# A change to a kernel

A Trainium2 kernel in Tile for eight cores. Each change is traced through the code before it is run; then its result is given, and at the end why.

## The inputs

From the reference program:

~~~python
kernel_name = 'mk_early_fusion_d1_tok_img2048_r4_8fb439'
~~~

The reference program's inputs, by name, type and shape, before any split over the cores:

~~~text
x: bfloat16 [8, 256, 64, 2]
txt: bfloat16 [8, 77, 512]
L0_tok_log_dt: bfloat16 [256]
L0_tok_B_ri: bfloat16 [256, 64, 2]
L0_tok_inv_A_real: bfloat16 [256, 64]
L0_tok_A_imag: bfloat16 [256, 64]
L0_attn_w_qkv: bfloat16 [512, 1536]
L0_attn_w_out: bfloat16 [512, 512]
L0_attn_decay_param: bfloat16 [16]
L0_ffn_w1: bfloat16 [2048, 512]
L0_ffn_b1: bfloat16 [2048]
L0_ffn_gamma: bfloat16 [2048]
L0_ffn_beta: bfloat16 [2048]
L0_ffn_w2: bfloat16 [512, 2048]
L0_ffn_b2: bfloat16 [512]
~~~

## The kernel

This version passes the check below.

~~~python
from concourse import mybir
from concourse.masks import make_identity
ALL = ("core_a", "core_b", "hbm")
F32 = mybir.dt.float32
BF = mybir.dt.bfloat16
H16 = mybir.dt.float16
ACT = mybir.ActivationFunctionType
OP = mybir.AluOpType
AX = mybir.AxisListType
ENG = mybir.EngineType
GROUPS = [list(range(8))]
LN2 = 0.6931471805599453
TILES = ((0, 128), (128, 128), (256, 77))
def input_shard_spec():
    return {
        "x": (None, ALL, None, None),
        "txt": (ALL, None, None),
        "L0_tok_log_dt": (ALL,),
        "L0_tok_B_ri": (ALL, None, None),
        "L0_tok_inv_A_real": (ALL, None),
        "L0_tok_A_imag": (ALL, None),
        "L0_ffn_w1": (ALL, None),
        "L0_ffn_w2": (None, ALL),
    }
def bc(ap, axis, n):
    v = ap.unsqueeze(axis)
    shape = list(v.shape)
    shape[axis] = n
    return v.broadcast_to(shape)
def kernel(tc, ins, outs):
    nc = tc.nc
    with tc.manual_schedule(engines={ENG.PE, ENG.Activation, ENG.DVE, ENG.SP}):
        body(tc, nc, ins, outs[0])
def body(tc, nc, ins, out):
    V, S, P, T = nc.vector, nc.scalar, nc.gpsimd, nc.tensor
    sb_cm = tc.sbuf_pool(name="sb", bufs=1)
    sb = sb_cm.__enter__()
    ps_cm = tc.psum_pool(name="ps", bufs=2)
    ps = ps_cm.__enter__()
    def bank(tag, shape, dt=F32, name="b"):
        return ps.tile(shape, dt, name=name, tag=tag, bufs=1 if tag in "oj" else 2)
    fp_cm = tc.sbuf_pool(name="fp", bufs=1)
    fp = fp_cm.__enter__()
    s1_cm = tc.sbuf_pool(name="s1", bufs=1)
    s1 = s1_cm.__enter__()
    pA = s1.tile([16, 2, 64], BF, name="pA")
    pL = s1.tile([16, 2], BF, name="pL")
    pI = s1.tile([16, 2, 64], BF, name="pI")
    pB = s1.tile([16, 2, 64, 2], BF, name="pB")
    xin = s1.tile([128, 2, 64, 2], BF, name="xin")
    S.dma_start(out=pL[:], in_=ins["L0_tok_log_dt"].rearrange("(h g) -> h g", g=2))
    nc.sync.dma_start(out=pA[:], in_=ins["L0_tok_inv_A_real"].rearrange("(h g) n -> h g n", g=2))
    S.dma_start(out=pI[:], in_=ins["L0_tok_A_imag"].rearrange("(h g) n -> h g n", g=2))
    nc.sync.dma_start(out=pB[:], in_=ins["L0_tok_B_ri"].rearrange("(h g) n r -> h g n r", g=2))
    nc.sync.dma_start(out=xin[:], in_=ins["x"].rearrange("c (h g) n r -> (c h) g n r", g=2))
    w1n = s1.tile([128, 2, 512], BF, name="w1n")
    w2n = s1.tile([128, 4, 256], BF, name="w2n")
    nc.sync.dma_start(out=w1n[:], in_=ins["L0_ffn_w1"].rearrange("(a p) d -> p a d", p=128))
    nc.sync.dma_start(out=w2n[:], in_=ins["L0_ffn_w2"].rearrange("(a p) f -> p a f", p=128))
    txn = s1.tile([77, 512], BF, name="txn")
    nc.sync.dma_start(out=txn[:], in_=ins["txt"].rearrange("b t d -> (b t) d"))
    decr = s1.tile([1, 16], BF, name="decr")
    nc.sync.dma_start(out=decr[:], in_=ins["L0_attn_decay_param"][:].unsqueeze(0))
    wq = sb.tile([128, 4, 1536], BF, name="wq")
    def load_wq(i):
        return nc.sync.dma_start(out=wq[:, i, :], in_=ins["L0_attn_w_qkv"][128 * i:128 * (i + 1), :])
    load_wq(0)
    load_wq(1)
    b1r = sb.tile([128, 2048], BF, name="b1r")
    b2b = sb.tile([128, 512], BF, name="b2b")
    gam = sb.tile([128, 2048], BF, name="gam")
    bet = sb.tile([128, 2048], BF, name="bet")
    wo = sb.tile([128, 4, 512], BF, name="wo")
    S.preload_act_table_set("natural_log_exp_and_others")
    idb = sb.tile([128, 128], BF, name="idb")
    make_identity(nc, idb[:])
    nln2 = s1.tile([128, 1], F32, name="nln2")
    P.memset(nln2[:], -LN2)
    Z = s1.tile([128, 2, 8, 2, 16], F32, name="Z")
    P.memset(Z[:, 0, 0], 1.0)
    P.memset(Z[:, 1, 0], 0.0)
    onesF = s1.tile([128, 128], F32, name="onesF")
    P.memset(onesF[:], 1.0)
    epst = sb.tile([128, 1], F32, name="epst")
    P.memset(epst[:], 1e-5)
    r1536 = sb.tile([128, 1], F32, name="r1536")
    P.memset(r1536[:], 1536.0)
    m1536 = sb.tile([128, 1], F32, name="m1536")
    P.memset(m1536[:], -1536.0)
    mhalf = sb.tile([128, 1], F32, name="mhalf")
    P.memset(mhalf[:], -0.5)
    idh = sb.tile([128, 128], H16, name="idh")
    P.tensor_copy(idh[:], idb[:])
    ndel = s1.tile([128, 130], F32, name="ndel")
    P.iota(ndel[:], pattern=[[-1, 130]], base=0, channel_multiplier=1, allow_small_or_imprecise_dtypes=True)
    P.tensor_scalar(ndel[:], ndel[:], 0.0, 1.0, op0=OP.min, op1=OP.mult)
    shm = sb.tile([128, 128], BF, name="shm")
    P.memset(shm[:], 0.0)
    P.memset(shm[0:1, 127:128], 1.0)
    onesD = sb.tile([128, 128], BF, name="onesD")
    P.memset(onesD[:], 1.0 / 512.0)
    ones1 = sb.tile([1, 128], BF, name="ones1")
    P.memset(ones1[:], 1.0)
    V.memset(b1r[:], 0.0)
    W = s1.tile([128, 2, 2, 8, 8, 16], BF, name="W")
    V.memset(W[0:64, :, 1].rearrange("p r c i h -> p r (c i h)"), 0.0)
    V.memset(W[64:128, :, 0].rearrange("p r c i h -> p r (c i h)"), 0.0)
    def warm(k):
        jb = bank("j", [128, 512], name="jb")
        for _ in range(k):
            T.matmul(jb[:], idb[:], wq[:, 0, 0:512], start=True, stop=True)
    pLb = s1.tile([16, 2, 64], BF, name="pLb")
    V.tensor_copy(pLb[:], bc(pL[:], 2, 64))
    fA, fL, fI = (t_[:].rearrange("h g n -> h (g n)") for t_ in (pA, pLb, pI))
    fB = pB[:].rearrange("h g n r -> h (g n) r")
    i16 = idb[0:16, 0:16]
    pp1 = bank("a", [128, 2, 16], name="pp1")
    T.matmul(pp1[:, 0], fL, i16, start=True, stop=True)
    T.matmul(pp1[:, 1], fA, i16, start=True, stop=False)
    T.matmul(pp1[:, 1], fL, i16, start=False, stop=True)
    ed = s1.tile([128, 2, 16], F32, name="ed")
    S.activation(ed[:, 1], pp1[:, 1], ACT.Exp, bias=nln2[:])
    S.activation(ed[:, 0], pp1[:, 0], ACT.Exp)
    pp2 = bank("t", [128, 3, 16], BF, name="pp2")
    T.transpose(pp2[:, 0], fI, i16)
    T.transpose(pp2[:, 1], fB[:, :, 0], i16)
    T.transpose(pp2[:, 2], fB[:, :, 1], i16)
    xp = bank("a", [128, 2, 128], BF, name="xp")
    xv = xin[:].rearrange("p g n r -> p (g n) r")
    for r in range(2):
        T.transpose(xp[:, r, :], xv[:, :, r], idb[:])
    ab = s1.tile([128, 2, 16], F32, name="ab")
    S.copy(ab[:], pp2[:, 1:3])
    C = s1.tile([128, 2, 8, 16], F32, name="C")
    S.copy(C[:].rearrange("p r c h -> p (r c h)"), xp[:].rearrange("p r f -> p (r f)"))
    dt = ed[:, 0]
    uz = s1.tile([128, 2, 16], F32, name="uz")
    V.tensor_scalar(uz[:, 0], ed[:, 1], 1.0, None, op0=OP.add, op1=OP.bypass)
    V.scalar_tensor_tensor(uz[:, 1], pp2[:, 0], 0.5, dt, op0=OP.mult, op1=OP.mult)
    sq = s1.tile([128, 2, 16], F32, name="sq")
    V.tensor_tensor(sq[:], uz[:], uz[:], op=OP.mult)
    den = s1.tile([128, 16], F32, name="den")
    V.tensor_tensor(den[:], sq[:, 0], sq[:, 1], op=OP.add)
    V.reciprocal(den[:], den[:])
    t2 = s1.tile([128, 2, 16], F32, name="t2")
    V.scalar_tensor_tensor(t2[:], uz[:], 2.0, bc(den[:], 1, 2), op0=OP.mult, op1=OP.mult)
    V.tensor_scalar(Z[:, 0, 1, 0], t2[:, 0], -1.0, None, op0=OP.add, op1=OP.bypass)
    V.tensor_scalar(Z[:, 1, 1, 0], t2[:, 1], -1.0, None, op0=OP.mult, op1=OP.bypass)
    nsq = [0]
    def csq(o, a):
        nsq[0] += 1
        p0 = s1.tile([128, 2, 16], F32, name=f"sq{nsq[0]}")
        V.tensor_tensor(p0[:], a, a, op=OP.mult)
        V.scalar_tensor_tensor(o[:, 1], a[:, 0], 2.0, a[:, 1], op0=OP.mult, op1=OP.mult)
        V.tensor_tensor(o[:, 0], p0[:, 0], p0[:, 1], op=OP.subtract)
    def cmul(eng, o, a, b, n, m, tag, cj=False):
        p0 = s1.tile([128, 2, n, m], F32, name=f"p0{tag}")
        p1 = s1.tile([128, 2, n, m], F32, name=f"p1{tag}")
        eng.tensor_tensor(p0[:], a, bc(bc(b[:, 0], 1, n), 1, 2), op=OP.mult)
        eng.tensor_tensor(p1[:], a, bc(bc(b[:, 1], 1, n), 1, 2), op=OP.mult)
        o0, o1 = (OP.add, OP.subtract) if cj else (OP.subtract, OP.add)
        eng.tensor_tensor(o[:, 0], p0[:, 0], p1[:, 1], op=o0)
        return eng.tensor_tensor(o[:, 1], p0[:, 1], p1[:, 0], op=o1)
    td = s1.tile([128, 2, 16], F32, name="td")
    P.tensor_tensor(td[:], t2[:], bc(dt, 1, 2), op=OP.mult)
    G = s1.tile([128, 2, 1, 16], F32, name="G")
    cmul(P, G[:], td[:].unsqueeze(2), ab[:], 1, 16, "g")
    Cp = s1.tile([128, 2, 8, 16], BF, name="Cp")
    cp_i = cmul(P, Cp[:], C[:], G[:, :, 0, :], 8, 16, "c")
    asum = s1.tile([128, 2], F32, name="asum")
    junk = s1.tile([128, 1024], BF, name="junk")
    S.activation(junk[:], w1n[:].rearrange("p a d -> p (a d)"), ACT.Abs, accum_out=asum[:, 0:1])
    S.activation(junk[:], w2n[:].rearrange("p a d -> p (a d)"), ACT.Abs, accum_out=asum[:, 1:2])
    psum2 = bank("t", [128, 2], name="psum2")
    T.matmul(psum2[:], onesF[:], asum[:], start=True, stop=True)
    csum = s1.tile([128, 2], F32, name="csum")
    csum_i = S.copy(csum[:], psum2[:])
    tT = sb.tile([128, 4, 77], BF, name="tT")
    ptx = bank("t", [128, 4, 78], BF, name="ptx")
    for i in range(4):
        T.transpose(ptx[:, i, 0:77], txn[:, 128 * i:128 * i + 128], idb[0:77, 0:77])
    S.copy(tT[:], ptx[:, :, 0:77])
    sqt2 = fp.tile([128, 4, 77], BF, name="sqt2")
    S.activation(sqt2[:], tT[:], ACT.Square)
    pdec = bank("t", [128, 16], name="pdec")
    T.matmul(pdec[:], ones1[:], decr[:], start=True, stop=True)
    lnd = sb.tile([128, 16], F32, name="lnd")
    S.activation(lnd[:], pdec[:], ACT.Exp, scale=-1.0)
    call = s1.tile([128, 8, 2], F32, name="call")
    with tc.issue_after(cp_i.ins):
        with tc.collective(replica_groups=GROUPS, shared_outs=[call[:]], sems=1, stream="s") as cc:
            (recv,) = cc.sems
            inc = cc.remote_dma_broadcast_einops(call[:], csum[:], remote_sem=recv, repeat="R p f -> S p R f")
            cc.wait_inc(recv, inc, acquire=[call[:]])
            call_send = cc.last_trigger
    for k in (1, 2):
        csq(Z[:, :, 2 * k, 0], Z[:, :, k, 0])
    csq(Z[:, :, 1, 1], Z[:, :, 4, 0])
    for k in (1, 2):
        csq(Z[:, :, 2 * k, 1], Z[:, :, k, 1])
    PP = s1.tile([128, 2, 8, 16], F32, name="PP")
    csq(PP[:, :, 1], Z[:, :, 4, 1])
    Zm = Z[:].rearrange("p r b c h -> p r b (c h)")
    cmul(V, Zm[:, :, 3:4], Zm[:, :, 2:3], Zm[:, :, 1], 1, 32, "z3")
    V.tensor_scalar(lnd[:], lnd[:], 1e30, 1.0, op0=OP.min, op1=OP.add)
    Z16 = s1.tile([128, 2, 8, 2, 16], H16, name="Z16")
    Z16m = Z16[:].rearrange("p r b c h -> p r b (c h)")
    S.copy(Z16[:, :, 0:5].rearrange("p r b c h -> p r (b c h)"), Z[:, :, 0:5].rearrange("p r b c h -> p r (b c h)"))
    cmul(V, Z16m[:, :, 5:8], Zm[:, :, 1:4], Zm[:, :, 4], 3, 32, "z5")
    P16 = s1.tile([128, 2, 8, 16], H16, name="P16")
    with tc.issue_after(call_send.ins):
        pa_i = cmul(P, PP[:, :, 2:3], PP[:, :, 1:2], PP[:, :, 1], 1, 16, "pa")
    ld = load_wq(2)
    tc.add_manual_dep(ld.ins, pa_i.ins.name,
                      mybir.DependencyInfo(mybir.DependencyClass.Sync, mybir.DependencyReason.DATA),
                      reason="the small gather goes first")
    load_wq(3)
    nc.sync.dma_start(out=wo[:], in_=ins["L0_attn_w_out"].rearrange("(a p) d -> p a d", p=128))
    nc.sync.dma_start(out=b1r[0:2, :], in_=ins["L0_ffn_b1"][:].unsqueeze(0).broadcast_to([2, 2048]))
    nc.sync.dma_start(out=b2b[:], in_=ins["L0_ffn_b2"][:].unsqueeze(0).broadcast_to([128, 512]))
    nc.sync.dma_start(out=gam[:], in_=ins["L0_ffn_gamma"][:].unsqueeze(0).broadcast_to([128, 2048]))
    nc.sync.dma_start(out=bet[:], in_=ins["L0_ffn_beta"][:].unsqueeze(0).broadcast_to([128, 2048]))
    cmul(P, PP[:, :, 3:5], PP[:, :, 1:3], PP[:, :, 2], 2, 16, "pb")
    cmul(P, P16[:, :, 5:8], PP[:, :, 1:4], PP[:, :, 4], 3, 16, "pc")
    for g in range(2):
        gs = slice(64 * g, 64 * g + 64)
        for r in range(2):
            S.copy(W[gs, r, g, :, 0, :], Cp[gs, r])
    S.activation(lnd[:], lnd[:], ACT.Ln)
    MM = sb.tile([128, 16, 130], BF, name="MM")
    EE = sb.tile([128, 16, 128], BF, name="EE")
    def mexp(h0, h1):
        for h in range(h0, h1):
            S.activation(MM[:, h, :], ndel[:], ACT.Exp, scale=lnd[:, h:h + 1])
    def esh(i):
        pe_ = bank("o", [128, 4, 128], name="pe_")
        T.matmul(pe_[:], shm[:], MM[:, 4 * i:4 * i + 4, 1:129], start=True, stop=True)
        return pe_
    mexp(0, 2)
    S.copy(P16[:, :, 1:5, :], PP[:, :, 1:5, :])
    mraw = s1.tile([128, 2], F32, name="mraw")
    for j in range(2):
        S.activation(junk[:, 0:8], call[:, :, j], ACT.Identity, scale=1.0 / (2048 * 512), accum_out=mraw[:, j:j + 1])
    mexp(2, 9)
    V16 = s1.tile([128, 2, 2, 64, 16], H16, name="V16")
    vp = s1.tile([128, 4, 8, 8, 16], H16, name="vp")
    for j, (ra, rb) in enumerate(((0, 0), (1, 1), (0, 1), (1, 0))):
        V.tensor_tensor(vp[:, j], bc(Z16[:, ra, :, 1], 2, 8), bc(Z16[:, rb, :, 0], 1, 8), op=OP.mult)
    fl = "p a b h -> p (a b h)"
    for r, o_ in ((0, OP.subtract), (1, OP.add)):
        V.tensor_tensor(V16[:, r, 0].rearrange("p j h -> p (j h)"), vp[:, 2 * r].rearrange(fl),
                        vp[:, 2 * r + 1].rearrange(fl), op=o_)
        S.copy(V16[:, r, 1].rearrange("p j h -> p (j h)"), V16[:, r, 0].rearrange("p j h -> p (j h)"))
    thr = sb.tile([128, 2, 2], F32, name="thr")
    V.tensor_scalar(thr[:, 0], mraw[:], 1e-5, 0.5, op0=OP.max, op1=OP.mult)
    V.tensor_scalar(thr[:, 1], mraw[:], 1e-5, -0.5, op0=OP.max, op1=OP.mult)
    mw = sb.tile([128, 2], F32, name="mw")
    Vw = V16[:].rearrange("p r d j h -> p r (d j) h")
    asrc = s1.tile([128, 8, 4, 16, 2], BF, name="asrc")
    def wgroup(eng, h0, h1):
        hs, nh = slice(h0, h1), h1 - h0
        pr = s1.tile([128, 4, 8, 7, nh], BF, name=f"pr{h0}")
        for j, (ra, rb) in enumerate(((0, 0), (1, 1), (1, 0), (0, 1))):
            eng.tensor_tensor(pr[:, j], bc(Cp[:, ra, :, hs], 2, 7), bc(P16[:, rb, 1:8, hs], 1, 8), op=OP.mult)
        for g in range(2):
            gs = slice(64 * g, 64 * g + 64)
            eng.tensor_tensor(W[gs, 0, g, :, 1:8, hs], pr[gs, 0], pr[gs, 1], op=OP.add)
            eng.tensor_tensor(W[gs, 1, g, :, 1:8, hs], pr[gs, 2], pr[gs, 3], op=OP.subtract)
    kp = [bank("ffot"[b], [128, 4, 2, 8, 8], name=f"kp{b}") for b in range(4)]
    def wmm(b):
        for h in range(4):
            for r in range(2):
                T.matmul(kp[b][:, h].rearrange("p g c i -> p (g c i)"), Vw[:, r, :, 4 * b + h],
                         W[:, r, :, :, :, 4 * b + h].rearrange("p g c i -> p (g c i)"),
                         start=(r == 0), stop=(r == 1))
    def evac(b, par):
        gs = slice(64 * par, 64 * par + 64)
        src = kp[b][gs, :, :, :, par::2].rearrange("p h g c i -> p (h g) c i")
        return asrc[gs, :, :, 4 * b:4 * b + 4, :].rearrange("p c i h g -> p (h g) c i"), src
    wgroup(P, 12, 16)
    wgroup(V, 0, 8)
    wgroup(V, 8, 12)
    st2 = bank("a", [128, 2, 128], name="st2")
    for i in range(4):
        T.matmul(st2[:, 0, 0:77], onesD[:], tT[:, i, :], start=(i == 0), stop=(i == 3))
    for i in range(4):
        T.matmul(st2[:, 1, 0:77], onesD[:], sqt2[:, i, :], start=(i == 0), stop=(i == 3))
    sgs = [[sb.tile([128, 1024], BF, name=f"sg{j}{u}") for u in range(2)] for j in range(2)]
    wts = [sb.tile([128, 2, 512], BF, name=f"wt{j}") for j in range(2)]
    def sign(j):
        wn = (w1n, w2n)[j][:].rearrange("p a d -> p (a d)")
        V.tensor_scalar(sgs[j][0][:], wn, thr[:, 0, j:j + 1], None, op0=OP.is_gt, op1=OP.bypass)
        V.tensor_scalar(sgs[j][1][:], wn, thr[:, 1, j:j + 1], -1.0, op0=OP.is_lt, op1=OP.mult)
    def wtrans(j, hb_):
        wp = bank("f" if hb_ else "o", [128, 512], name="wp")
        for c_ in range(4):
            if j == 0:
                kd, a = 2 * hb_ + c_ // 2, c_ % 2
                off = 512 * a + 128 * kd
            else:
                off = 256 * c_ + 128 * hb_
            for u in range(2):
                T.matmul(wp[:, 128 * c_:128 * c_ + 128], sgs[j][u][:, off:off + 128], idb[:],
                         start=(u == 0), stop=(u == 1))
        return wp
    lnst = {}
    def stats_act(t, st):
        n = TILES[t][1]
        mb = fp.tile([128, n], BF, name="mb", tag="mb", bufs=2)
        S.copy(mb[:], st[:, 0, 0:n])
        ms = fp.tile([128, n], F32, name="ms", tag="ms", bufs=2)
        S.activation(ms[:], st[:, 0, 0:n], ACT.Square)
        lnst[t] = (mb, ms, st)
    def hview(t):
        return tT[:] if t == 2 else kTv[:, :, 4 * t:4 * t + 4, :]
    def like(t, ap):
        return ap if t == 2 else ap.rearrange("p i (r h) -> p i r h", r=4)
    def ln_xm(t):
        n = TILES[t][1]
        mb = lnst[t][0]
        xm = fp.tile([128, 4, n], BF, name="xm", tag="xm", bufs=2)
        mv = mb[:] if t == 2 else mb[:].rearrange("p (r h) -> p r h", r=4)
        V.tensor_tensor(like(t, xm[:]), hview(t), bc(mv, 1, 4), op=OP.subtract)
        return xm
    def ln_var(t):
        n = TILES[t][1]
        _, ms, st = lnst[t]
        va = fp.tile([128, n], F32, name="va", tag="va", bufs=2)
        V.tensor_tensor(va[:], st[:, 1, 0:n], ms[:], op=OP.subtract)
        V.tensor_scalar(va[:], va[:], 0.0, None, op0=OP.max, op1=OP.bypass)
        S.activation(va[:], va[:], ACT.Ln, bias=epst[:])
        rs = fp.tile([128, n], BF, name="rs", tag="rs", bufs=2)
        S.activation(rs[:], va[:], ACT.Exp, scale=-0.5)
        return rs
    def ln_xn(t, xm, rs):
        n = TILES[t][1]
        xn = fp.tile([128, 4, n], BF, name="xn", tag="xn", bufs=3)
        V.tensor_tensor(xn[:], xm[:], bc(rs[:], 1, 4), op=OP.mult)
        return xn
    stats_act(2, st2)
    mexp(9, 16)
    P.affine_select(out=MM[:], in_=MM[:], compare_op=OP.is_ge, fill=0.0, base=0, pattern=[[0, 16], [1, 130]],
                    channel_multiplier=-1)
    warm(28)
    wmm(0)
    wmm(1)
    wmm(3)
    wmm(2)
    for b in range(2):
        for par in range(2):
            S.copy(*evac(b, par))
    xm2 = ln_xm(2)
    rs2_ = ln_var(2)
    V.tensor_copy(*evac(3, 0))
    S.copy(*evac(3, 1))
    V.tensor_copy(*evac(2, 0))
    S.copy(*evac(2, 1))
    xn2 = ln_xn(2, xm2, rs2_)
    warm(3)
    kT = sb.tile([128, 8, 128], BF, name="kT")
    with tc.collective(replica_groups=GROUPS, shared_outs=[kT[:]], sems=1, stream="k") as cc:
        (recv,) = cc.sems
        inc = cc.remote_dma_broadcast_einops(kT[:], asrc[:].rearrange("p c i h g -> p c (i h g)"),
                                             remote_sem=recv, rearrange="R P S F -> S P R F")
        cc.wait_inc(recv, inc, acquire=[kT[:]])
        kT_send = cc.last_trigger
    kTv = kT[:].rearrange("p r (i h) -> p i r h", i=4)
    wall = []
    def wsend(j):
        al = sb.tile([128, 8, 1024], BF, name=f"wall{j}")
        with tc.issue_after(kT_send.ins):
            with tc.collective(replica_groups=GROUPS, shared_outs=[al[:]], sems=1, stream=f"w{j}") as cc:
                (recv,) = cc.sems
                inc = cc.remote_dma_broadcast_einops(al[:], wts[j][:].rearrange("p a b -> p (a b)"), remote_sem=recv,
                                                     repeat="R p f -> S p R f")
                cc.wait_inc(recv, inc, acquire=[al[:]])
        wall.append(al)
    class St:
        pass
    A, B, X = St(), St(), St()
    tl = [A, B, X]
    for t, s in enumerate(tl):
        s.t, (s.t0, s.n) = t, TILES[t]
        s.sm = {}
    X.xn = xn2
    hd = "p (h d) -> p h d"
    hK = sb.tile([128, 4, 8, 32], BF, name="hK")
    hls = []
    for n in (128, 128, 77):
        h_ = fp.tile([n, 128], BF, name=f"hl{len(hls)}")
        P.memset(h_[:], 0.0)
        hls.append(h_)
    def small(s, nm, w=1, dt_=F32):
        s.sm[nm] = fp.tile([s.n, w], dt_, name=f"{nm}{s.t}")
        return s.sm[nm][:]
    def get(s, nm):
        return s.sm[nm][:]
    def tile_(pool, s, nm, shape, bufs, dt_=BF):
        v = pool.tile(shape, dt_, name=nm, tag=nm, bufs=bufs)
        setattr(s, nm, v)
        return v
    def sqt(s):
        tile_(fp, s, "sqt", [128, 4, s.n], 2)
        V.tensor_tensor(like(s.t, s.sqt[:]), hview(s.t), hview(s.t), op=OP.mult)
    def st(s):
        s.st = bank("t", [128, 2, 128], name="st")
        hv = hview(s.t)
        for i in range(4):
            T.matmul(s.st[:, 0, 0:s.n], onesD[:], hv[:, i], start=(i == 0), stop=(i == 3))
        for i in range(4):
            T.matmul(s.st[:, 1, 0:s.n], onesD[:], s.sqt[:, i, :], start=(i == 0), stop=(i == 3))
    def mb(s):
        stats_act(s.t, s.st)
    def xm(s):
        s.xm = ln_xm(s.t)
    def va(s):
        _, ms, st_ = lnst[s.t]
        tile_(fp, s, "va_", [128, s.n], 2, F32)
        V.tensor_tensor(s.va_[:], st_[:, 1, 0:s.n], ms[:], op=OP.subtract)
        V.tensor_scalar(s.va_[:], s.va_[:], 0.0, None, op0=OP.max, op1=OP.bypass)
    def lnv(s):
        S.activation(s.va_[:], s.va_[:], ACT.Ln, bias=epst[:])
        tile_(fp, s, "rs_", [128, s.n], 2)
        S.activation(s.rs_[:], s.va_[:], ACT.Exp, scale=-0.5)
    def xn(s):
        s.xn = ln_xn(s.t, s.xm, s.rs_)
    def proj(s, j, nm, tag):
        b_ = bank(tag, [s.n, 512], name=nm)
        for i in range(4):
            T.matmul(b_[:], s.xn[:, i, :], wq[:, i, 512 * j:512 * j + 512], start=(i == 0), stop=(i == 3))
        return b_
    def kp(s):
        s.kps = proj(s, 1, "kps", "a")
    def vp(s):
        s.vps = proj(s, 2, "vps", "a")
    def qp(s):
        s.qps = proj(s, 0, "qps", "f")
    def rk(s):
        S.activation(tile_(fp, s, "rk", [s.n, 512], 2)[:], s.kps[:], ACT.Relu)
    def ek(s):
        S.activation(tile_(fp, s, "ek", [s.n, 512], 2)[:], s.kps[:], ACT.Exp)
    def rq(s):
        S.activation(tile_(fp, s, "rq", [s.n, 512], 2)[:], s.qps[:], ACT.Relu)
    def eq(s):
        S.activation(tile_(fp, s, "eq", [s.n, 512], 2)[:], s.qps[:], ACT.Exp)
    def qm(s, eng):
        if eng == "V":
            V.tensor_scalar(s.eq[:], s.eq[:], 1.0, None, op0=OP.min, op1=OP.bypass)
        else:
            P.tensor_scalar(s.eq[:], s.eq[:], 1.0, 0.0, op0=OP.min, op1=OP.max)
    def qx(s):
        tile_(fp, s, "qx", [s.n, 16, 32], 3)
        P.tensor_tensor(s.qx[:].rearrange("p h d -> p (h d)"), s.eq[:], s.rq[:], op=OP.add)
    def kk(s):
        tile_(fp, s, "kk", [s.n, 16, 2, 32], 3)
        V.scalar_tensor_tensor(s.kk[:, :, 0, :], s.ek[:].rearrange(hd, h=16), 1.0, s.rk[:].rearrange(hd, h=16),
                               op0=OP.min, op1=OP.add)
    def kv(s):
        V.tensor_tensor(s.kk[:, :, 1, :], s.kk[:, :, 0, :], s.vps[:].rearrange(hd, h=16), op=OP.mult)
    def Sm(s, hf):
        n = s.n
        if hf == 0:
            s.S = [bank("t", [n, 8, 64], name=f"S{u}") for u in range(2)]
        for h in range(8):
            T.matmul(s.S[hf][:, h, :], MM[0:n, 8 * hf + h, 0:n], s.kk[:, 8 * hf + h].rearrange("p s d -> p (s d)"),
                     start=(h == 0), stop=(s.t == 0), skip_group_check=True)
    def Em(s, hf):
        n, pv = s.n, tl[s.t - 1]
        for h in range(8):
            T.matmul(s.S[hf][:, h, :], EE[:, 8 * hf + h, 0:n], pv.S16[:, 8 * hf + h].rearrange("p s d -> p (s d)"),
                     start=False, stop=True, skip_group_check=True)
    def Sev(s, hf):
        if hf == 0:
            tile_(fp, s, "S16", [s.n, 16, 2, 32], 2)
        S.copy(s.S16[:, 8 * hf:8 * hf + 8].rearrange("p h s d -> p h (s d)"), s.S[hf][:])
    def num(s):
        P.tensor_tensor(tile_(fp, s, "num", [s.n, 16, 32], 2)[:], s.qx[:], s.S16[:, :, 1, :], op=OP.mult)
    def t1(s):
        V.tensor_tensor(tile_(fp, s, "t1", [s.n, 16, 32], 2)[:], s.qx[:], s.S16[:, :, 0, :], op=OP.mult)
    def den(s):
        dn = small(s, "dn", 16)
        V.tensor_reduce(dn, s.t1[:], axis=AX.X, op=OP.add)
        V.tensor_scalar(dn, dn, 1e-6, None, op0=OP.max, op1=OP.bypass)
        with nc.allow_low_precision(reason="a factor of bf16 products"):
            V.reciprocal(small(s, "rden", 16, BF), dn)
    def at(s):
        V.tensor_tensor(tile_(fp, s, "at", [s.n, 16, 32], 2)[:], s.num[:], bc(get(s, "rden"), 2, 32), op=OP.mult)
    def pat(s):
        n = s.n
        s.pat = bank("o", [128, 4, 128], BF, name="pat")
        atf = s.at[:].rearrange("p h d -> p (h d)")
        for m in range(4):
            T.transpose(s.pat[:, m, 0:n], atf[:, 128 * m:128 * m + 128], idb[0:n, 0:n])
    def copy(eng, o, i):
        if eng == "A":
            S.copy(o, i)
        else:
            (V if eng == "V" else P).tensor_copy(o, i)
    def atT(s, eng):
        copy(eng, tile_(fp, s, "atT", [128, 4, s.n], 2)[:], s.pat[:, :, 0:s.n])
    def hk(t_):
        P.tensor_copy(hK[:, :, 4 * t_:4 * t_ + 4, :], kTv[:, :, 4 * t_:4 * t_ + 4, :])
    def ph0(s):
        s.ph = bank("a", [s.n, 512], name="ph")
        for i in range(4):
            T.matmul(s.ph[:, 128 * i:128 * i + 128],
                     tT[:, i, :] if s.t == 2 else hK[:, i, 4 * s.t:4 * s.t + 4, :].rearrange("p r h -> p (r h)"),
                     idb[:], start=(i == 0), stop=False, skip_group_check=True)
    def ph(s):
        for m in range(4):
            T.matmul(s.ph[:], s.atT[:, m, :], wo[:, m, :], start=False, stop=(m == 3), skip_group_check=True)
    def bn(s):
        V.bn_stats(small(s, "bst", 6), s.ph[:])
        V.bn_aggr(small(s, "mv", 2), get(s, "bst"))
    def nm(s):
        V.tensor_scalar(small(s, "nm"), get(s, "mv")[:, 0:1], -1.0, None, op0=OP.mult, op1=OP.bypass)
    def rsl(s):
        r = small(s, "rsl")
        P.tensor_scalar(r, get(s, "mv")[:, 1:2], 1e-5, 1.0, op0=OP.add, op1=OP.mult)
        P.tensor_tensor(r, r, mhalf[0:s.n, :], op=OP.pow)
    def cn(s):
        S.activation(tile_(f2, s, "cn", [s.n, 512], 2, F32)[:], s.ph[:], ACT.Identity, bias=get(s, "nm"))
    def hb(s):
        tile_(f2, s, "hb", [s.n, 512], 3, F32)
        P.tensor_scalar(s.hb[:], s.cn[:], get(s, "mv")[:, 0:1], 1.0, op0=OP.add, op1=OP.mult)
        P.tensor_tensor(s.hb[:], s.hb[:], b2b[0:s.n, :], op=OP.add)
    def am(s):
        V.tensor_reduce(small(s, "am"), s.cn[:], axis=AX.X, op=OP.max, apply_absolute_value=True)
    def qs(s):
        V.tensor_scalar(small(s, "m2"), get(s, "am"), get(s, "rsl"), 1e-5, op0=OP.mult, op1=OP.max)
        V.reciprocal(small(s, "rc"), get(s, "m2"))
        V.tensor_scalar(small(s, "qs"), get(s, "rc"), get(s, "rsl"), 127.0, op0=OP.mult, op1=OP.mult)
    def q1(s):
        S.activation(tile_(f2, s, "q1", [s.n, 512], 2, H16)[:], s.cn[:], ACT.Identity, bias=r1536[0:s.n, :],
                     scale=get(s, "qs"))
    def hl(s):
        n = s.n
        s.hl = hls[s.t]
        V.tensor_scalar(small(s, "iv"), get(s, "rc"), imw[0:n, 0:1], 127.0, op0=OP.mult, op1=OP.mult)
        V.tensor_scalar(small(s, "dq1"), get(s, "m2"), mw[0:n, 0:1], 1.0 / 127.0, op0=OP.mult, op1=OP.mult)
        V.tensor_copy(s.hl[:, 0:1], get(s, "iv"))
        V.tensor_tensor(s.hl[:, 1:2], get(s, "iv"), s.hl[:, 0:1], op=OP.subtract)
    def pt(s):
        n = s.n
        s.pt = bank("t", [128, 4, 128], H16, name="pt")
        for i in range(4):
            T.transpose(s.pt[:, i, 0:n], s.q1[:, 128 * i:128 * i + 128], idh[0:n, 0:n])
    def pb(s):
        s.pb = bank("o", [128, 128], BF, name="pb")
        T.transpose(s.pb[:, 0:s.n], s.hl[:], idb[0:s.n, 0:s.n])
    def xq(s):
        V.tensor_scalar(tile_(f2, s, "xq", [128, 4, s.n], 2)[:], s.pt[:, :, 0:s.n], -1536.0, None,
                        op0=OP.add, op1=OP.bypass)
    def hlT(s):
        V.tensor_copy(tile_(f2, s, "hlT", [128, s.n], 2)[:], s.pb[:, 0:s.n])
        tile_(f2, s, "g", [s.n, 2048], 2, H16)
        small(s, "sa", 4)
        small(s, "s2", 4)
    def f1(s, f):
        s.pf = getattr(s, "pf", {})
        pf = s.pf[f] = bank("f", [s.n, 512], name="pf")
        for i in range(4):
            T.matmul(pf[:].rearrange("p (r f) -> p r f", r=2), s.xq[:, i, :],
                     wall[0][:].rearrange("p r (k f) -> p r k f", k=4)[:, 2 * f:2 * f + 2, i, :],
                     start=(i == 0), stop=False)
        T.matmul(pf[:], s.hlT[:], b1r[:, 512 * f:512 * f + 512], start=False, stop=True)
    def gl(s, f):
        S.activation(s.g[:, 512 * f:512 * f + 512], s.pf[f][:], ACT.Gelu, scale=get(s, "dq1"),
                     accum_out=get(s, "sa")[:, f:f + 1])
    SQ = "AAA"
    def sq(s, f):
        gf = s.g[:, 512 * f:512 * f + 512]
        if SQ[s.t] == "A":
            jk = f2.tile([s.n, 512], H16, name="jk", tag="jk", bufs=1)
            S.activation(jk[:], gf, ACT.Square, accum_out=get(s, "s2")[:, f:f + 1])
        else:
            if not hasattr(s, "b2"):
                s.b2 = fp.tile([s.n, 4, 6], F32, name=f"b2{s.t}")
            V.bn_stats(s.b2[:, f], gf)
    def ms(s):
        if SQ[s.t] == "A":
            mu, mm, vr, s4 = (small(s, k) for k in ("mu", "mm", "vr", "s4"))
            V.tensor_reduce(mu, get(s, "sa"), axis=AX.X, op=OP.add)
            V.tensor_reduce(s4, get(s, "s2"), axis=AX.X, op=OP.add)
            V.tensor_scalar(mu, mu, 1.0 / 2048.0, None, op0=OP.mult, op1=OP.bypass)
            V.tensor_tensor(mm, mu, mu, op=OP.mult)
            V.scalar_tensor_tensor(vr, s4, 1.0 / 2048.0, mm, op0=OP.mult, op1=OP.subtract)
            s.mu_, s.vr_ = mu, vr
        else:
            mv2 = small(s, "mv2", 2)
            V.bn_aggr(mv2, s.b2[:])
            s.mu_, s.vr_ = mv2[:, 0:1], mv2[:, 1:2]
    def rs2(s):
        r = small(s, "rs2")
        P.tensor_scalar(r, s.vr_, 0.0, 1e-5, op0=OP.max, op1=OP.add)
        P.tensor_tensor(r, r, mhalf[0:s.n, :], op=OP.pow)
    PC = (1152, 1408, 1280)
    def yh(s):
        pc = PC[s.t]
        tile_(f2, s, "y", [s.n, 2048], 2, H16)
        V.tensor_scalar(s.y[:, pc:], s.g[:, pc:], s.mu_, get(s, "rs2"), op0=OP.subtract, op1=OP.mult)
    def yp(s):
        n, pc = s.n, PC[s.t]
        P.tensor_tensor(s.y[:, pc:], s.y[:, pc:], gam[0:n, pc:], op=OP.mult)
        P.tensor_tensor(s.y[:, pc:], s.y[:, pc:], bet[0:n, pc:], op=OP.add)
    def yl(s):
        n, pc = s.n, PC[s.t]
        V.tensor_scalar(s.y[:, 0:pc], s.g[:, 0:pc], s.mu_, get(s, "rs2"), op0=OP.subtract, op1=OP.mult)
        V.tensor_tensor(s.y[:, 0:pc], s.y[:, 0:pc], gam[0:n, 0:pc], op=OP.mult)
        V.tensor_tensor(s.y[:, 0:pc], s.y[:, 0:pc], bet[0:n, 0:pc], op=OP.add)
    def am2(s, u):
        pc = PC[s.t]
        if u == 0:
            small(s, "am2", 2)
        V.tensor_reduce(get(s, "am2")[:, u:u + 1], s.y[:, 0:pc] if u == 0 else s.y[:, pc:], axis=AX.X, op=OP.max,
                        apply_absolute_value=True)
    def qs2(s):
        n = s.n
        m2, rc = small(s, "m2b"), small(s, "rcb")
        V.tensor_scalar(m2, get(s, "am2")[:, 0:1], get(s, "am2")[:, 1:2], 1e-5, op0=OP.max, op1=OP.max)
        V.reciprocal(rc, m2)
        V.tensor_scalar(small(s, "qs2"), rc, 127.0, None, op0=OP.mult, op1=OP.bypass)
        V.tensor_scalar(small(s, "dq2"), m2, mw[0:n, 1:2], 1.0 / 127.0, op0=OP.mult, op1=OP.mult)
        tile_(f2, s, "q2", [n, 2048], 1, H16)
        tile_(f2, s, "gq", [128, 16, n], 2)
    def q2(s, q, eng):
        c = slice(512 * q, 512 * q + 512)
        if eng in "VG":
            (V if eng == "V" else P).tensor_scalar(s.q2[:, c], s.y[:, c], get(s, "qs2"),
                                                   1536.0 if eng == "V" else r1536[0:s.n, :],
                                                   op0=OP.mult, op1=OP.add)
        else:
            S.activation(s.q2[:, c], s.y[:, c], ACT.Identity, bias=r1536[0:s.n, :], scale=get(s, "qs2"))
    def pg(s, hf):
        n = s.n
        s.pg = getattr(s, "pg", {})
        s.pg[hf] = bank("t", [128, 8, 128], H16, name="pg")
        for i in range(8):
            c0 = 128 * (8 * hf + i)
            T.transpose(s.pg[hf][:, i, 0:n], s.q2[:, c0:c0 + 128], idh[0:n, 0:n])
    def gq(s, hf, eng):
        o_, i_ = s.gq[:, 8 * hf:8 * hf + 8, :], s.pg[hf][:, :, 0:s.n]
        if eng == "V":
            V.tensor_scalar(o_, i_, -1536.0, None, op0=OP.add, op1=OP.bypass)
        else:
            S.activation(o_, i_, ACT.Identity, bias=m1536[:])
    def po(s, hf):
        if hf == 0:
            s.po = bank("o", [s.n, 512], name="po")
        for i in range(8 * hf, 8 * hf + 8):
            T.matmul(s.po[:], s.gq[:, i, :],
                     wall[1][:].rearrange("p r (b d) -> p (r b) d", b=2)[:, i, :], start=(i == 0), stop=(i == 15))
    def ot(s):
        V.scalar_tensor_tensor(tile_(f2, s, "ot", [s.n, 512], 2)[:], s.po[:], get(s, "dq2"), s.hb[:],
                               op0=OP.mult, op1=OP.add)
    def og(s):
        t, t0, n = s.t, s.t0, s.n
        o_ = f2.tile([n, 8, 512], BF, name="og", tag="og", bufs=2)
        with tc.collective(replica_groups=GROUPS, shared_outs=[o_[:]], sems=1, stream=f"o{t}") as cc:
            (recv,) = cc.sems
            inc = cc.remote_dma_broadcast_einops(o_[:], s.ot[:], remote_sem=recv, repeat="R p f -> S p R f")
            cc.wait_inc(recv, inc, acquire=[o_[:]])
        nc.sync.dma_start(out=out[:, t0:t0 + n, :].rearrange("b p d -> p b d"), in_=o_[:])
    wps, pes = {}, {}
    def wtr(j, h_):
        wps[j, h_] = wtrans(j, h_)
    def wcopy(j, h_, eng):
        copy(eng, wts[j][:, h_], wps[j, h_][:])
    def es(i):
        pes[i] = esh(i)
    def ec(i, eng):
        copy(eng, EE[:, 4 * i:4 * i + 4, :], pes[i][:])
    imw = sb.tile([128, 2], F32, name="imw")
    V.tensor_scalar(mw[:], mraw[:], 1e-5, None, op0=OP.max, op1=OP.bypass)
    V.reciprocal(imw[:], mw[:])
    def gtab():
        dummy = fp.tile([1, 1], F32, name="dummy")
        S.activation(dummy[:], epst[0:1, :], ACT.Gelu)
    sign(0)
    sign(1)
    s1_cm.__exit__(None, None, None)
    f2_cm = tc.sbuf_pool(name="f2", bufs=1, reuse_waits="tile")
    f2 = f2_cm.__enter__()
    ph0(X)
    es(1)
    qp(X)
    ec(1, "A")
    es(0)
    eq(X)
    hk(1)
    sqt(B)
    wtr(1, 1)
    ec(0, "V")
    rq(X)
    st(B)
    hk(0)
    wcopy(1, 1, "A")
    qm(X, "V")
    es(3)
    sqt(A)
    qx(X)
    wtr(0, 1)
    mb(B)
    ec(3, "V")
    st(A)
    wcopy(0, 1, "A")
    va(B)
    kp(X)
    mb(A)
    xm(B)
    lnv(B)
    va(A)
    es(2)
    ek(X)
    xn(B)
    lnv(A)
    ec(2, "V")
    warm(1)
    kp(B)
    rk(X)
    xm(A)
    xn(A)
    qp(B)
    ek(B)
    kk(X)
    rk(B)
    kp(A)
    rq(B)
    kk(B)
    eq(B)
    qp(A)
    ek(A)
    qm(B, "G")
    rk(A)
    vp(A)
    qx(B)
    eq(A)
    kk(A)
    gtab()
    wtr(1, 0)
    kv(A)
    qm(A, "G")
    wcopy(1, 0, "V")
    warm(1)
    Sm(A, 0)
    rq(A)
    vp(B)
    Sev(A, 0)
    qx(A)
    Sm(A, 1)
    kv(B)
    wtr(0, 0)
    Sev(A, 1)
    wcopy(0, 0, "A")
    Sm(B, 0)
    num(A)
    t1(A)
    Em(B, 0)
    vp(X)
    den(A)
    Sev(B, 0)
    wsend(0)
    Sm(B, 1)
    Em(B, 1)
    kv(X)
    Sev(B, 1)
    at(A)
    warm(1)
    Sm(X, 0)
    pat(A)
    num(B)
    t1(B)
    Em(X, 0)
    den(B)
    atT(A, "A")
    Sm(X, 1)
    Em(X, 1)
    Sev(X, 0)
    ph0(A)
    ph(A)
    Sev(X, 1)
    at(B)
    num(X)
    t1(X)
    pat(B)
    bn(A)
    atT(B, "A")
    nm(A)
    rsl(A)
    den(X)
    cn(A)
    warm(7)
    ph0(B)
    hb(A)
    ph(B)
    am(A)
    qs(A)
    bn(B)
    q1(A)
    wsend(1)
    hl(A)
    rsl(B)
    warm(6)
    pt(A)
    nm(B)
    pb(A)
    xq(A)
    cn(B)
    hlT(A)
    at(X)
    warm(1)
    f1(A, 0)
    hb(B)
    am(B)
    qs(B)
    f1(A, 1)
    gl(A, 0)
    hl(B)
    sq(A, 0)
    pat(X)
    f1(A, 2)
    gl(A, 1)
    atT(X, "V")
    sq(A, 1)
    ph(X)
    q1(B)
    pb(B)
    gl(A, 2)
    bn(X)
    pt(B)
    f1(A, 3)
    sq(A, 2)
    hlT(B)
    nm(X)
    rsl(X)
    xq(B)
    cn(X)
    f1(B, 0)
    gl(A, 3)
    am(X)
    hb(X)
    sq(A, 3)
    qs(X)
    f1(B, 1)
    gl(B, 0)
    ms(A)
    q1(X)
    f1(B, 2)
    hl(X)
    sq(B, 0)
    rs2(A)
    gl(B, 1)
    pb(X)
    pt(X)
    hlT(X)
    yh(A)
    xq(X)
    sq(B, 1)
    warm(1)
    f1(B, 3)
    yp(A)
    yl(A)
    gl(B, 2)
    sq(B, 2)
    f1(X, 0)
    gl(B, 3)
    am2(A, 0)
    sq(B, 3)
    f1(X, 1)
    gl(X, 0)
    ms(B)
    f1(X, 2)
    gl(X, 1)
    am2(A, 1)
    rs2(B)
    sq(X, 0)
    f1(X, 3)
    gl(X, 2)
    qs2(A)
    sq(X, 2)
    q2(A, 2, "V")
    q2(A, 0, "G")
    yh(B)
    yl(B)
    gl(X, 3)
    q2(A, 1, "G")
    sq(X, 3)
    q2(A, 3, "G")
    warm(5)
    pg(A, 0)
    sq(X, 1)
    yp(B)
    pg(A, 1)
    gq(A, 0, "A")
    am2(B, 0)
    gq(A, 1, "A")
    warm(1)
    po(A, 0)
    ms(X)
    am2(B, 1)
    rs2(X)
    po(A, 1)
    qs2(B)
    yh(X)
    q2(B, 2, "A")
    q2(B, 0, "G")
    q2(B, 1, "V")
    yl(X)
    q2(B, 3, "A")
    yp(X)
    warm(1)
    pg(B, 0)
    pg(B, 1)
    gq(B, 0, "A")
    ot(A)
    gq(B, 1, "A")
    am2(X, 0)
    warm(3)
    po(B, 0)
    og(A)
    am2(X, 1)
    po(B, 1)
    qs2(X)
    q2(X, 0, "V")
    q2(X, 3, "A")
    q2(X, 1, "V")
    q2(X, 2, "V")
    pg(X, 0)
    ot(B)
    pg(X, 1)
    gq(X, 0, "V")
    og(B)
    gq(X, 1, "A")
    po(X, 0)
    po(X, 1)
    ot(X)
    og(X)
    f2_cm.__exit__(None, None, None)
    fp_cm.__exit__(None, None, None)
    ps_cm.__exit__(None, None, None)
    sb_cm.__exit__(None, None, None)
~~~

## The check

Each version is built for the chip and then run in the instruction-level simulator with its race detector on. The run must end, and the outputs must be finite and agree with the reference within bounds. A version can fail by a data race, a semaphore race, a deadlock, NaN or inf, wrong values, a read of memory that it has not written, or a refusal by the build. The simulator fills memory that was never written with NaN and refuses most reads of bytes that still belong to an earlier tile. Tile gives a tile its slot at its first write; tiles of one tag take their slots in the order in which the code first writes them, while other ready work may be reordered; a deadlock over slots is found when the kernel is built.

## Change 1, to the kernel above

~~~diff
--- before.py
+++ after.py
@@ -1,4 +1,5 @@
 from concourse import mybir
+from concourse.libnrt import PhysicalAddress, get_dma_mask_from_physical, logical_to_physical_core_id
 from concourse.masks import make_identity
 ALL = ("core_a", "core_b", "hbm")
 F32 = mybir.dt.float32
@@ -651,16 +652,29 @@
             T.matmul(s.po[:], s.gq[:, i, :],
                      wall[1][:].rearrange("p r (b d) -> p (r b) d", b=2)[:, i, :], start=(i == 0), stop=(i == 15))
     def ot(s):
-        V.scalar_tensor_tensor(tile_(f2, s, "ot", [s.n, 512], 2)[:], s.po[:], get(s, "dq2"), s.hb[:],
-                               op0=OP.mult, op1=OP.add)
-    def og(s):
-        t, t0, n = s.t, s.t0, s.n
-        o_ = f2.tile([n, 8, 512], BF, name="og", tag="og", bufs=2)
-        with tc.collective(replica_groups=GROUPS, shared_outs=[o_[:]], sems=1, stream=f"o{t}") as cc:
+        s.og = f2.tile([s.n, 8, 512], BF, name="og", tag="og", bufs=2)
+        V.scalar_tensor_tensor(s.og[:, 0, :], s.po[:], get(s, "dq2"), s.hb[:], op0=OP.mult, op1=OP.add)
+    def og(s, c0, w):
+        cols = slice(c0, c0 + w)
+        if c0 == 0:
+            s.recv = None
+        with tc.collective(replica_groups=GROUPS, shared_outs=[s.og[:, :, cols]], sems=1, stream=f"o{s.t}{c0}") as cc:
             (recv,) = cc.sems
-            inc = cc.remote_dma_broadcast_einops(o_[:], s.ot[:], remote_sem=recv, repeat="R p f -> S p R f")
-            cc.wait_inc(recv, inc, acquire=[o_[:]])
-        nc.sync.dma_start(out=out[:, t0:t0 + n, :].rearrange("b p d -> p b d"), in_=o_[:])
+            for arm in tc.SwitchCoreId([ENG.Pool, ENG.SP], n=128):
+                rank, here = arm.logical % 8, arm.pa.phys
+                root = arm.logical - rank
+                if rank:
+                    there = logical_to_physical_core_id(root)
+                    pa = PhysicalAddress.from_phys(there)
+                    cc.remote_dma(s.og[:, rank, cols], s.og[:, 0, cols], remote_sem=recv, pid=pa.pnc,
+                                  routing_id=pa.rid, dma_engine_mask=get_dma_mask_from_physical(here, there))
+                else:
+                    cc.wait_entry_barrier(synchronizes=[s.og[:, 1:, cols]])
+                    n_ = sum(bin(get_dma_mask_from_physical(logical_to_physical_core_id(root + k), here)).count("1")
+                             for k in range(1, 8))
+                    cc.wait_inc(recv, n_, acquire=[s.og[:, 1:, cols]])
+                    nc.sync.dma_start(out=out[:, s.t0:s.t0 + s.n, cols].rearrange("b p d -> p b d"),
+                                      in_=s.og[:, :, cols])
     wps, pes = {}, {}
     def wtr(j, h_):
         wps[j, h_] = wtrans(j, h_)
@@ -917,7 +931,7 @@
     am2(X, 0)
     warm(3)
     po(B, 0)
-    og(A)
+    og(A, 0, 512)
     am2(X, 1)
     po(B, 1)
     qs2(X)
@@ -929,12 +943,12 @@
     ot(B)
     pg(X, 1)
     gq(X, 0, "V")
-    og(B)
+    og(B, 0, 512)
     gq(X, 1, "A")
     po(X, 0)
     po(X, 1)
     ot(X)
-    og(X)
+    og(X, 0, 512)
     f2_cm.__exit__(None, None, None)
     fp_cm.__exit__(None, None, None)
     ps_cm.__exit__(None, None, None)
~~~

### Trace

1. The diff, hunk by hunk.
   - Imports: `PhysicalAddress`, `get_dma_mask_from_physical` and `logical_to_physical_core_id`.
   - `ot`: tag "ot" disappears. `s.og`, [n, 8, 512] bf16, tag "og", bufs=2, is now created in `ot`, and VectorE writes row 0 of it.
   - `og(s, c0, w)`: the broadcast to all cores becomes a gather to rank 0 through `tc.SwitchCoreId([ENG.Pool, ENG.SP], n=128)`, with semaphore `recv`, a counted wait and an output store inside the rank 0 arm only.
   - Three call sites pass `(0, 512)`.

2. New names. `s.recv = None` is never read. With c0 = 0 and w = 512, `cols` is 0..511, so every access covers whole rows. The stream names become o00, o10 and o20, which are distinct from each other and from "s", "k", "w0" and "w1". `s.og` is set by `ot(A)`, `ot(B)` and `ot(X)`, each printed before its own `og` call. The method name `og` and the attribute `s.og` do not clash, because `og` is a local function and `s` is an `St` object.

3. Is the new VectorE operand legal? `V.scalar_tensor_tensor(s.og[:, 0, :], s.po[:], get(s, "dq2"), s.hb[:], ...)` has one PSUM tensor input (`po`, tag "o"), one SBUF tensor (`hb`, fp32) and a [n, 1] scalar. The Trainium skill's page on PSUM allows at most one PSUM tensor input, which holds here. The output is bf16 in SBUF, shape [n, 512] with contiguous columns, the same dtype the old `ot` tile had. All start at partition 0. The operation and the rounding do not change.

4. Space. The old code held 2 slots of "ot" at 512 × 2 = 1024 bytes plus 2 slots of "og" at 8192 bytes. The new code holds only the "og" slots, so it shrinks by 2048 bytes a partition.

5. Slots of "og". First writes were formerly those of the collective; now they are `ot(A)`, `ot(B)`, `ot(X)` on VectorE. A takes slot 0, B slot 1, and X must wait for the release of A. Can VectorE stall for ever at `ot(X)`? The last VectorE instruction in the listing is `ot(X)`, and `og(A)` needs only `ot(A)`, already executed. On rank 0 the release of A needs the recv wait and the store; on ranks 1 to 7 it needs the read of `s.og[:, 0, cols]`. None of these needs `ot(X)` on any core. The order A, B, X is the same on all cores, so the offset in SBUF is the same on sender and receiver. No cycle arises here.

6. Remote landing. Rank 3, a middle trip: `rank = 3`, `root = arm.logical - 3`, target `s.og[:, 3, cols]` on the root, source its own row 0. Rank 1 writes row 1 and rank 7 writes row 7. On the root, row 0 is its own VectorE result. The old pattern "R p f -> S p R f" put core R in row R too, so the store `"b p d -> p b d"` gives batch row R the same values. Every row the root's store reads has a writer: row 0 from `ot`, rows 1 to 7 from seven senders.

7. Can a sender reach the root's slot too early? For X the root's slot 0 may still be read by A's store. The root declares `shared_outs=[s.og[:, :, cols]]` and `cc.wait_entry_barrier(synchronizes=[s.og[:, 1:, cols]])`. The sender arms call no barrier by name; they call `cc.remote_dma`. In the old code `remote_dma_broadcast_einops` also had no printed barrier call, and the entry handshake belonged to the collective. Whether `remote_dma` waits for the destination's readiness lies inside the builder and is not printed. The root's explicit call fits a design in which an arm that sends does the wait itself and an arm that does not must name it. No printed line shows an unordered write.

8. Local overlap on the root: `ot` writes row 0 while remote writes take rows 1 to 7. These are disjoint bytes. The declared shared region includes row 0, which orders the collective after `ot` through the tile's access history, so the sender's row 0 is complete before it is read.

9. Semaphore count. Sender k increments `recv` once per engine in `get_dma_mask_from_physical(here, there)`, with here = physical k and there = physical root. The root sums the bit counts of `get_dma_mask_from_physical(phys(root + k), here)` for k = 1..7, with its own `here` as the destination. The arguments match in order: source, destination. If each mask has m bits, both sides give 7m. Can different increments meet the wait? The wait is for the full sum, so no proper subset of senders reaches it. The DMA page of the Trainium skill says only the full count shows that all data landed, and each engine's increment lands after that engine's data. Whether `remote_dma` adds one per mask bit is not printed; the count is built on that assumption.

10. Root store. `nc.sync.dma_start` sits after `wait_inc(..., acquire=[s.og[:, 1:, cols]])` in the same arm. Rows 1 to 7 are acquired and row 0 hangs on VectorE's tracked write. SP has only the later `og` stores behind it, so a wait on SP holds up nothing else.

11. Pool queue. Sends go out from Pool in the arms. After `og(A)` the Pool work is `og(B)` and `og(X)`; q2 of X uses V and A, and Pool's `yp(X)` stands earlier. Pool is outside `manual_schedule`, so ready work may move, but the switch is one block on every core. If root Pool waits for entries from all cores at A, each sender reaches A without needing B. No deadlock is visible.

12. What of ranks 1 to 7's `out`? They no longer write it. Before, all eight cores stored the full `out[:, t0:t0+n, :]`. If the check reads the output of every core, seven stay unwritten and show NaN; if it reads the first core, all 333 rows (128 + 128 + 77) of all 8 batches are written. `input_shard_spec` names inputs only, and no printed line decides this. The `n=128` arms cover logical ids 0 to 127, with root always a multiple of 8, so cores 0..7 have root 0.

13. Unwritten bytes on ranks 1 to 7: rows 1 to 7 of `s.og` are never written or read there. The sender reads row 0 only, so no NaN moves.

14. Weighing. Data, slots, counts and order close on printed lines. What remains is which cores' output counts (E if all do) and the builder's acceptance of a switch inside a collective (H). The riskiest access is the remote write into `s.og[:, rank, cols]` while the slot is being reused, closed by the `shared_outs` declaration and, if the design in step 7 holds, by the wait that an arm that sends does itself. The forecast is a pass, with an unwritten output on seven cores as the chief doubt.

Verdict before the run: it passes the check (chance of passing: 62 in 100).

### Result

The version passed the check.

## Why change 1 passed

A near version read memory that it had not written, or went out of bounds:

~~~text
concourse.bass_interp.WorkerFailure: Worker process crashed during simulation: 2 (exit code 1), 4 (exit code 1), 6 (exit code 1), 7 (exit code 1), 8 (exit code 1)
Worker 2 raised RuntimeError: Attempt to read data for sbuf tensor og_1315 (id: 259) accessed memory that's potentially conflicting with
- vp_333 (line 247, id: 80)
- asrc_346 (line 260, id: 83)
- pr12_351 (line 263, id: 84)
~~~

From that version to this one:

~~~diff
--- before.py
+++ after.py
@@ -661,5 +661,5 @@
         with tc.collective(replica_groups=GROUPS, shared_outs=[s.og[:, :, cols]], sems=1, stream=f"o{s.t}{c0}") as cc:
             (recv,) = cc.sems
-            for arm in tc.SwitchCoreId([ENG.Pool], n=128):
+            for arm in tc.SwitchCoreId([ENG.Pool, ENG.SP], n=128):
                 rank, here = arm.logical % 8, arm.pa.phys
                 root = arm.logical - rank
@@ -674,5 +674,6 @@
                              for k in range(1, 8))
                     cc.wait_inc(recv, n_, acquire=[s.og[:, 1:, cols]])
-        nc.sync.dma_start(out=out[:, s.t0:s.t0 + s.n, cols].rearrange("b p d -> p b d"), in_=s.og[:, :, cols])
+                    nc.sync.dma_start(out=out[:, s.t0:s.t0 + s.n, cols].rearrange("b p d -> p b d"),
+                                      in_=s.og[:, :, cols])
     wps, pes = {}, {}
     def wtr(j, h_):
~~~

The place that could most easily have broken is the output store. `in_=s.og[:, :, cols]` reads all eight rows of the tile, but only the root's tile receives rows 1 to 7. `cc.remote_dma(s.og[:, rank, cols], s.og[:, 0, cols], ..., pid=pa.pnc, ...)` sends each other core's row 0 to the root. On those cores only `ot` writes the local tile, and only row 0.

The line that keeps this right is the store's position: `nc.sync.dma_start(...)` stands in the `else:` arm, and `ENG.SP` is in `tc.SwitchCoreId([ENG.Pool, ENG.SP], n=128)`. On the root, row 0 comes from `ot` and rows 1 to 7 from the senders. `cc.wait_inc(recv, n_, acquire=[s.og[:, 1:, cols]])` makes the store's read of them wait for the seven senders' count.

The near version stored after the switch, on every core. Its message names a read of `og_1315` over bytes of `vp_333`, `asrc_346` and `pr12_351`. Those are tiles of `s1`, closed before `f2` opens, so rows never written in `og` still belonged to them. The printed text does not map worker numbers to ranks. The passing version still makes the root's read, after the same count, and drops only the other cores' reads, so the fault lay in theirs. The deciding rule, from the check and the message, is that the simulator refuses most reads of bytes that still belong to an earlier tile, the near version's store included.

On a chip. No chip run of this version is shown, and a pass in the simulator leaves that open.

The trace in hindsight. The forecast was right. Steps 6 and 13 decided it: every row the root stores has a writer, and the other cores read "row 0 only".

Step 14 says too much in "Data, slots, counts and order close on printed lines": by steps 7 and 9 themselves, the senders' handshake and the increment per mask bit are not printed. The other steps hold. Step 14 also ranked slot reuse as the riskiest access; the near run shows the sharper one was the store, which step 13 had closed.

Steps 7, 8 and 9 rested on builder behaviour not printed: the senders' entry handshake, ordering through `shared_outs`, and one increment per mask bit. The pass agrees with them in the simulator. Step 12's doubt is settled for this check: seven cores that store nothing to `out` do not fail it. The acceptance of a switch inside a collective, left open in step 14, is settled too.

To carry over. When a broadcast becomes a gather to one core, check that every read of the gathered rows, the output store above all, runs only on the core where those rows are written.
